# Reordering the opening section on the Vector, Scalar and Tensor engines: window-score maxima, the global-maximum pre-pass halves and the deep weight scaling

A Trainium2 kernel in raw Bass, reviewed for correctness before it was run.

## The reference

~~~python
import numpy as np
import jax
import jax.numpy as jnp
def _softmax(x, axis=-1):
    return jax.nn.softmax(x, axis=axis)
def _gelu(x):
    return jax.nn.gelu(x, approximate=True)
def _silu(x):
    return jax.nn.silu(x)
def _sigmoid(x):
    return jax.nn.sigmoid(x)
def _layernorm(x, axis=-1, eps=1e-05):
    m = jnp.mean(x, axis=axis, keepdims=True)
    v = jnp.var(x, axis=axis, keepdims=True)
    return (x - m) / jnp.sqrt(v + eps)
def _scatter_add(tgt, idx, src, axis=0):
    return tgt.at[idx].add(src)
def _segment_sum(src, seg, n):
    return jax.ops.segment_sum(src, seg, n)
kernel_name = 'mk_prb_d2_jaxref_r8_63bffe'
def setup_inputs(seed: int=0):
    np.random.seed(seed)
    _w = jnp.asarray
    def _L0_attn_setup():
        import jax, jax.numpy as jnp
        import numpy as np
        D_MODEL = 128
        N_HEADS = 16
        HEAD_DIM = D_MODEL // N_HEADS
        WINDOW = 128
        LOCAL_BLOCK = 32
        LATENT_TOKENS = 64
        LATENT_D = 32
        LATENT_HEADS = 4
        LATENT_HD = LATENT_D // LATENT_HEADS
        NEG = -1000000000.0
        def _local_attention(q, k, v):
            B, H, S, hd = q.shape
            bs = min(S, max(WINDOW, LOCAL_BLOCK))
            nb = S // bs
            w = WINDOW
            L = bs + w - 1
            k_pad = jnp.pad(k, ((0, 0), (0, 0), (w - 1, 0), (0, 0)))
            v_pad = jnp.pad(v, ((0, 0), (0, 0), (w - 1, 0), (0, 0)))
            starts = jnp.arange(nb) * bs
            idx = starts[:, None] + jnp.arange(L)[None, :]
            kb = k_pad[:, :, idx]
            vb = v_pad[:, :, idx]
            qb = q.reshape(B, H, nb, bs, hd)
            q_pos = starts[:, None] + jnp.arange(bs)[None, :]
            k_gpos = starts[:, None] + jnp.arange(L)[None, :] - (w - 1)
            dist = q_pos[:, :, None] - k_gpos[:, None, :]
            allowed = (dist > 0) & (dist <= w) & (k_gpos[:, None, :] >= 0)
            scale = 1.0 / np.sqrt(hd)
            scores = jnp.einsum('bhnqd,bhnkd->bhnqk', qb, kb) * scale
            scores = jnp.where(allowed, scores, NEG)
            attn = jax.nn.softmax(scores, axis=-1)
            attn = jnp.where(allowed.any(-1)[None, None, :, :, None], attn, 0.0)
            out = jnp.einsum('bhnqk,bhnkd->bhnqd', attn, vb)
            return out.reshape(B, H, S, hd)
        key = jax.random.key(seed)
        ks = jax.random.split(key, 14)
        B, S = (2, 512)
        s = 0.02
        f32 = jnp.float32
        return {'x': jax.random.normal(ks[0], (B, S, D_MODEL), f32), 'qkv_w': jax.random.normal(ks[1], (D_MODEL, 3 * D_MODEL), f32) * s, 'qkv_b': jnp.zeros((3 * D_MODEL,), f32), 'rq_w': jax.random.normal(ks[2], (D_MODEL, LATENT_D), f32) * s, 'rq_b': jnp.zeros((LATENT_D,), f32), 'rkv_w': jax.random.normal(ks[3], (D_MODEL, 2 * LATENT_D), f32) * s, 'rkv_b': jnp.zeros((2 * LATENT_D,), f32), 'rout_w': jax.random.normal(ks[4], (LATENT_D, D_MODEL), f32) * s, 'rout_b': jnp.zeros((D_MODEL,), f32), 'out_w': jax.random.normal(ks[5], (D_MODEL, D_MODEL), f32) * s, 'out_b': jnp.zeros((D_MODEL,), f32), 'gl_w': jax.random.normal(ks[6], (HEAD_DIM, 1), f32) * s, 'gr_w': jax.random.normal(ks[7], (HEAD_DIM, 1), f32) * s}
    _L0_attn_in = _L0_attn_setup()
    def _L0_ffn_setup():
        import jax, jax.numpy as jnp
        import numpy as np
        LN_EPS = 0.001
        EPS = 1e-05
        QB = 128.0
        def ste_round(x):
            return x + jax.lax.stop_gradient(jnp.round(x) - x)
        key = jax.random.key(seed)
        k1, k2 = jax.random.split(key)
        x = jax.random.normal(k1, (4, 1024, 128), dtype=jnp.float32)
        weight = jax.random.normal(k2, (128, 128), dtype=jnp.float32) * 0.02
        ln_gamma = jnp.ones((128,), dtype=jnp.float32)
        ln_beta = jnp.zeros((128,), dtype=jnp.float32)
        return {'x': x, 'weight': weight, 'ln_gamma': ln_gamma, 'ln_beta': ln_beta}
    _L0_ffn_in = _L0_ffn_setup()
    def _L1_attn_setup():
        import jax, jax.numpy as jnp
        import numpy as np
        B, T, C, H = (4, 128, 128, 16)
        D = C // H
        def _expmap0_split(u):
            mink = -u[..., :1] ** 2 + jnp.sum(u[..., 1:] ** 2, axis=-1, keepdims=True)
            nomin = jnp.sqrt(jnp.maximum(mink, 1e-08))
            time = jnp.cosh(nomin)
            space = jnp.sinh(nomin) * u[..., 1:] / nomin
            return (time, space)
        key = jax.random.key(seed)
        ks = jax.random.split(key, 6)
        s = 1.0 / np.sqrt(C)
        return {'x': jax.random.normal(ks[0], (B, T, C), jnp.float32), 'W_qkv': jax.random.normal(ks[1], (C, 3 * C), jnp.float32) * s, 'b_qkv': jnp.zeros((3 * C,), jnp.float32), 'W_out': jax.random.normal(ks[2], (C, C), jnp.float32) * s, 'b_out': jnp.zeros((C,), jnp.float32), 'w_sur': jax.random.normal(ks[3], (C,), jnp.float32) * s, 'b_sur': jnp.zeros((), jnp.float32), 'threshold': jnp.float32(0.5)}
    _L1_attn_in = _L1_attn_setup()
    def _L1_ffn_setup():
        import jax, jax.numpy as jnp
        import numpy as np
        D_IN, D_HID = (128, 512)
        def _ternary(key, shape):
            return jax.random.randint(key, shape, -1, 2).astype(jnp.float32)
        def _tlin(x, w, s):
            return jnp.einsum('bsi,oi->bso', x, w) * s
        key = jax.random.key(seed)
        ks = jax.random.split(key, 12)
        inv = lambda fan: 1.0 / np.sqrt(fan).astype(np.float32)
        return {'x': jax.random.normal(ks[0], (4, 256, D_IN), dtype=jnp.float32), 'w1_w': _ternary(ks[1], (D_HID, D_IN)), 'w1_s': jax.random.uniform(ks[2], (D_HID,), dtype=jnp.float32) * inv(D_IN), 'w2_w': _ternary(ks[3], (D_HID, D_IN)), 'w2_s': jax.random.uniform(ks[4], (D_HID,), dtype=jnp.float32) * inv(D_IN), 'h1_w': _ternary(ks[5], (D_HID, D_HID)), 'h1_s': jax.random.uniform(ks[6], (D_HID,), dtype=jnp.float32) * inv(D_HID), 'h2_w': _ternary(ks[7], (D_HID, D_HID)), 'h2_s': jax.random.uniform(ks[8], (D_HID,), dtype=jnp.float32) * inv(D_HID), 'w3_w': _ternary(ks[9], (D_IN, D_HID)), 'w3_s': jax.random.uniform(ks[10], (D_IN,), dtype=jnp.float32) * inv(D_HID)}
    _L1_ffn_in = _L1_ffn_setup()
    _d = {'L0_attn_x': _L0_attn_in['x'], 'L0_attn_qkv_w': _L0_attn_in['qkv_w'], 'L0_attn_qkv_b': _L0_attn_in['qkv_b'], 'L0_attn_rq_w': _L0_attn_in['rq_w'], 'L0_attn_rq_b': _L0_attn_in['rq_b'], 'L0_attn_rkv_w': _L0_attn_in['rkv_w'], 'L0_attn_rkv_b': _L0_attn_in['rkv_b'], 'L0_attn_rout_w': _L0_attn_in['rout_w'], 'L0_attn_rout_b': _L0_attn_in['rout_b'], 'L0_attn_out_w': _L0_attn_in['out_w'], 'L0_attn_out_b': _L0_attn_in['out_b'], 'L0_attn_gl_w': _L0_attn_in['gl_w'], 'L0_attn_gr_w': _L0_attn_in['gr_w'], 'L0_ffn_weight': _L0_ffn_in['weight'], 'L0_ffn_ln_gamma': _L0_ffn_in['ln_gamma'], 'L0_ffn_ln_beta': _L0_ffn_in['ln_beta'], 'L1_attn_W_qkv': _L1_attn_in['W_qkv'], 'L1_attn_b_qkv': _L1_attn_in['b_qkv'], 'L1_attn_W_out': _L1_attn_in['W_out'], 'L1_attn_b_out': _L1_attn_in['b_out'], 'L1_attn_w_sur': _L1_attn_in['w_sur'], 'L1_attn_b_sur': _L1_attn_in['b_sur'], 'L1_attn_threshold': _L1_attn_in['threshold'], 'L1_ffn_w1_w': _L1_ffn_in['w1_w'], 'L1_ffn_w1_s': _L1_ffn_in['w1_s'], 'L1_ffn_w2_w': _L1_ffn_in['w2_w'], 'L1_ffn_w2_s': _L1_ffn_in['w2_s'], 'L1_ffn_h1_w': _L1_ffn_in['h1_w'], 'L1_ffn_h1_s': _L1_ffn_in['h1_s'], 'L1_ffn_h2_w': _L1_ffn_in['h2_w'], 'L1_ffn_h2_s': _L1_ffn_in['h2_s'], 'L1_ffn_w3_w': _L1_ffn_in['w3_w'], 'L1_ffn_w3_s': _L1_ffn_in['w3_s']}
    _x0 = _d['L0_attn_x']
    _d['L0_attn_x'] = jax.random.normal(jax.random.fold_in(jax.random.key(seed), 1), (32, 256, 128), dtype=_x0.dtype)
    del _x0
    return _d
def reference(L0_attn_x, L0_attn_qkv_w, L0_attn_qkv_b, L0_attn_rq_w, L0_attn_rq_b, L0_attn_rkv_w, L0_attn_rkv_b, L0_attn_rout_w, L0_attn_rout_b, L0_attn_out_w, L0_attn_out_b, L0_attn_gl_w, L0_attn_gr_w, L0_ffn_weight, L0_ffn_ln_gamma, L0_ffn_ln_beta, L1_attn_W_qkv, L1_attn_b_qkv, L1_attn_W_out, L1_attn_b_out, L1_attn_w_sur, L1_attn_b_sur, L1_attn_threshold, L1_ffn_w1_w, L1_ffn_w1_s, L1_ffn_w2_w, L1_ffn_w2_s, L1_ffn_h1_w, L1_ffn_h1_s, L1_ffn_h2_w, L1_ffn_h2_s, L1_ffn_w3_w, L1_ffn_w3_s):
    def _L0_attn_ref(x, qkv_w, qkv_b, rq_w, rq_b, rkv_w, rkv_b, rout_w, rout_b, out_w, out_b, gl_w, gr_w):
        import jax, jax.numpy as jnp
        import numpy as np
        D_MODEL = 128
        N_HEADS = 16
        HEAD_DIM = D_MODEL // N_HEADS
        WINDOW = 128
        LOCAL_BLOCK = 32
        LATENT_TOKENS = 64
        LATENT_D = 32
        LATENT_HEADS = 4
        LATENT_HD = LATENT_D // LATENT_HEADS
        NEG = -1000000000.0
        def _local_attention(q, k, v):
            B, H, S, hd = q.shape
            bs = min(S, max(WINDOW, LOCAL_BLOCK))
            nb = S // bs
            w = WINDOW
            L = bs + w - 1
            k_pad = jnp.pad(k, ((0, 0), (0, 0), (w - 1, 0), (0, 0)))
            v_pad = jnp.pad(v, ((0, 0), (0, 0), (w - 1, 0), (0, 0)))
            starts = jnp.arange(nb) * bs
            idx = starts[:, None] + jnp.arange(L)[None, :]
            kb = k_pad[:, :, idx]
            vb = v_pad[:, :, idx]
            qb = q.reshape(B, H, nb, bs, hd)
            q_pos = starts[:, None] + jnp.arange(bs)[None, :]
            k_gpos = starts[:, None] + jnp.arange(L)[None, :] - (w - 1)
            dist = q_pos[:, :, None] - k_gpos[:, None, :]
            allowed = (dist > 0) & (dist <= w) & (k_gpos[:, None, :] >= 0)
            scale = 1.0 / np.sqrt(hd)
            scores = jnp.einsum('bhnqd,bhnkd->bhnqk', qb, kb) * scale
            scores = jnp.where(allowed, scores, NEG)
            attn = jax.nn.softmax(scores, axis=-1)
            attn = jnp.where(allowed.any(-1)[None, None, :, :, None], attn, 0.0)
            out = jnp.einsum('bhnqk,bhnkd->bhnqd', attn, vb)
            return out.reshape(B, H, S, hd)
        B, S, D = x.shape
        qkv = x @ qkv_w + qkv_b
        q, k, v = jnp.split(qkv, 3, axis=-1)
        def heads(t):
            return t.reshape(B, S, N_HEADS, HEAD_DIM).transpose(0, 2, 1, 3)
        local = _local_attention(heads(q), heads(k), heads(v))
        chunk = -(-S // min(LATENT_TOKENS, S))
        nlat = S // chunk
        pooled = x.reshape(B, nlat, chunk, D).mean(axis=2)
        chunk_ids = jnp.arange(S) // chunk
        rq = (x @ rq_w + rq_b).reshape(B, S, LATENT_HEADS, LATENT_HD).transpose(0, 2, 1, 3)
        rkv = pooled @ rkv_w + rkv_b
        rk, rv = jnp.split(rkv, 2, axis=-1)
        rk = rk.reshape(B, nlat, LATENT_HEADS, LATENT_HD).transpose(0, 2, 1, 3)
        rv = rv.reshape(B, nlat, LATENT_HEADS, LATENT_HD).transpose(0, 2, 1, 3)
        lscale = 1.0 / np.sqrt(LATENT_HD)
        lscores = jnp.einsum('bhsd,bhld->bhsl', rq, rk) * lscale
        lat_allowed = jnp.arange(nlat)[None, :] < chunk_ids[:, None]
        lscores = jnp.where(lat_allowed[None, None], lscores, NEG)
        lattn = jax.nn.softmax(lscores, axis=-1)
        lattn = jnp.where(lat_allowed.any(-1)[None, None, :, None], lattn, 0.0)
        lat_out = jnp.einsum('bhsl,bhld->bhsd', lattn, rv)
        lat_out = lat_out.transpose(0, 2, 1, 3).reshape(B, S, LATENT_D)
        remote = lat_out @ rout_w + rout_b
        remote_h = remote.reshape(B, S, N_HEADS, HEAD_DIM).transpose(0, 2, 1, 3)
        gate = jax.nn.sigmoid(local @ gl_w + remote_h @ gr_w)
        mixed = gate * local + (1.0 - gate) * remote_h
        mixed = mixed.transpose(0, 2, 1, 3).reshape(B, S, D)
        return mixed @ out_w + out_b
    def _L0_ffn_ref(x, weight, ln_gamma, ln_beta):
        import jax, jax.numpy as jnp
        import numpy as np
        LN_EPS = 0.001
        EPS = 1e-05
        QB = 128.0
        def ste_round(x):
            return x + jax.lax.stop_gradient(jnp.round(x) - x)
        mu = jnp.mean(x, axis=-1, keepdims=True)
        var = jnp.var(x, axis=-1, keepdims=True)
        xn = (x - mu) * jax.lax.rsqrt(var + LN_EPS) * ln_gamma + ln_beta
        beta = jnp.mean(jnp.abs(weight))
        w_q = jnp.clip(ste_round(weight / (beta + EPS)), -1.0, 1.0)
        gamma = jnp.max(jnp.abs(xn))
        xq = jnp.clip(xn * QB / gamma, -QB + EPS, QB - EPS)
        y = jnp.einsum('bsd,du->bsu', xq, w_q)
        return y * (gamma * beta / QB)
    def _L1_attn_ref(x, W_qkv, b_qkv, W_out, b_out, w_sur, b_sur, threshold):
        import jax, jax.numpy as jnp
        import numpy as np
        B, T, C, H = (4, 128, 128, 16)
        D = C // H
        def _expmap0_split(u):
            mink = -u[..., :1] ** 2 + jnp.sum(u[..., 1:] ** 2, axis=-1, keepdims=True)
            nomin = jnp.sqrt(jnp.maximum(mink, 1e-08))
            time = jnp.cosh(nomin)
            space = jnp.sinh(nomin) * u[..., 1:] / nomin
            return (time, space)
        Bx, Tx, Cx = x.shape
        importance = jax.nn.sigmoid(jnp.einsum('btc,c->bt', x, w_sur) + b_sur)
        spikes = (importance > threshold).astype(x.dtype)
        spike_mask = spikes[:, None, :, None]
        qkv = x @ W_qkv + b_qkv
        qkv = qkv.reshape(Bx, Tx, 3, H, D).transpose(2, 0, 3, 1, 4)
        q, k, v = (qkv[0], qkv[1], qkv[2])
        tq, sq = _expmap0_split(q)
        tk, sk = _expmap0_split(k)
        neg_inner = jnp.einsum('bhie,bhje->bhij', tq, tk) - jnp.einsum('bhid,bhjd->bhij', sq, sk)
        dist = jnp.arccosh(jnp.maximum(neg_inner, 1.0 + 1e-07))
        scores = -dist ** 2 / np.sqrt(D)
        causal = jnp.tril(jnp.ones((Tx, Tx), dtype=bool))
        scores = jnp.where(causal[None, None], scores, -jnp.inf)
        attn = jax.nn.softmax(scores, axis=-1) * spike_mask
        y = jnp.einsum('bhij,bhjd->bhid', attn, v)
        y = y.transpose(0, 2, 1, 3).reshape(Bx, Tx, Cx)
        return y @ W_out + b_out
    def _L1_ffn_ref(x, w1_w, w1_s, w2_w, w2_s, h1_w, h1_s, h2_w, h2_s, w3_w, w3_s):
        import jax, jax.numpy as jnp
        import numpy as np
        D_IN, D_HID = (128, 512)
        def _ternary(key, shape):
            return jax.random.randint(key, shape, -1, 2).astype(jnp.float32)
        def _tlin(x, w, s):
            return jnp.einsum('bsi,oi->bso', x, w) * s
        h = jax.nn.silu(_tlin(x, w1_w, w1_s)) * _tlin(x, w2_w, w2_s)
        h = jax.nn.gelu(_tlin(h, h1_w, h1_s), approximate=False)
        h = jax.nn.gelu(_tlin(h, h2_w, h2_s), approximate=False)
        return _tlin(h, w3_w, w3_s)
    x = L0_attn_x
    xn = _layernorm(x, axis=-1)
    x = x + _L0_attn_ref(xn, L0_attn_qkv_w, L0_attn_qkv_b, L0_attn_rq_w, L0_attn_rq_b, L0_attn_rkv_w, L0_attn_rkv_b, L0_attn_rout_w, L0_attn_rout_b, L0_attn_out_w, L0_attn_out_b, L0_attn_gl_w, L0_attn_gr_w) + _L0_ffn_ref(xn, L0_ffn_weight, L0_ffn_ln_gamma, L0_ffn_ln_beta)
    xn = _layernorm(x, axis=-1)
    x = x + _L1_attn_ref(xn, L1_attn_W_qkv, L1_attn_b_qkv, L1_attn_W_out, L1_attn_b_out, L1_attn_w_sur, L1_attn_b_sur, L1_attn_threshold) + _L1_ffn_ref(xn, L1_ffn_w1_w, L1_ffn_w1_s, L1_ffn_w2_w, L1_ffn_w2_s, L1_ffn_h1_w, L1_ffn_h1_s, L1_ffn_h2_w, L1_ffn_h2_s, L1_ffn_w3_w, L1_ffn_w3_s)
    return x
_drawn_inputs = setup_inputs
def setup_inputs(seed=0):
    import zlib
    import numpy as np
    out = dict(_drawn_inputs(seed))
    spreads = {'L0_attn_qkv_b': (0.0, 0.1),
     'L0_attn_rq_b': (0.0, 0.1),
     'L0_attn_rkv_b': (0.0, 0.1),
     'L0_attn_rout_b': (0.0, 0.1),
     'L0_attn_out_b': (0.0, 0.1),
     'L0_ffn_ln_gamma': (1.0, 0.2),
     'L0_ffn_ln_beta': (0.0, 0.1),
     'L1_attn_b_qkv': (0.0, 0.1),
     'L1_attn_b_out': (0.0, 0.1)}
    factors = {}
    for name, (base, spread) in spreads.items():
        noise = np.random.default_rng([zlib.crc32(name.encode()), seed]).standard_normal(out[name].shape)
        drawn = base * np.exp(spread * noise) if base else spread * noise
        out[name] = jnp.asarray(drawn.astype(out[name].dtype))
    for name, factor in factors.items():
        out[name] = (out[name] * factor).astype(out[name].dtype)
    return out
~~~

## The kernel before

This version passed the check below.

Parts that the change does not touch are left out, as marked.

~~~python
from contextlib import ExitStack
import numpy as np
import concourse.bass as bass
from concourse import mybir
F32 = mybir.dt.float32
BF16 = mybir.dt.bfloat16
I32 = mybir.dt.int32
ALU = mybir.AluOpType
ACT = mybir.ActivationFunctionType
AX_X = mybir.AxisListType.X
P = 128
NB, T, D = 32, 256, 128
BLK = T // P
H, HD = 16, 8
HP = H // 2
NLAT, LH, LD = 64, 4, 32
POOL = T // NLAT
HID = 512
HC = HID // P
BANK = 512
VC = HD + 2
QW = P // 2
SPAN = T - QW
SLOTS = [(0, 0), (0, 1), (0, 2), (1, 0), (1, 1), (1, 2), (2, 0), (2, 1)]
MLO = 32
BIG = 1e30
SCALE = float(1.0 / np.sqrt(HD))
LN_EPS, FFN_LN_EPS, FFN_EPS, QB = 1e-5, 1e-3, 1e-5, 128.0
MIN_COSH = float(np.float32(1.0 + 1e-7))
PRE = 16
PRE_CHUNKS = NB * T // (P * PRE)
HALVES = ((0, 0), (0, 1), (1, 0), (1, 1), (2, 0), (2, 1), (3, 1), (3, 0))
BY_VECTOR = 6
SCOLS = H * T + H * P
UNIT = 2 * BANK
UNITS = SCOLS // UNIT
def shape_constants():
# ... lines 38 to 46 left out
    c["win0"] = np.tile(neg(first), (1, 4)).astype(bf)
    both = np.concatenate([neg(prev), neg(own)], 1)
    c["win1"] = np.concatenate([np.tile(both[:, a * QW:a * QW + SPAN], (1, 2)) for a in range(2)], 1).astype(bf)
    c["cau0"] = np.tile(-neg(k <= q), (1, 4)).astype(bf)
# ... lines 51 to 53 left out
    c["lat_mask"] = np.tile(neg((lat[None, :] < chunk) | ((chunk == 0) & (lat[None, :] == 0))), (1, LH)).astype(np.float32)
# ... lines 55 to 67 left out
    c["lat_least"] = np.tile(np.where(np.arange(T) < POOL, 3e38, 0.5).astype(np.float32), (2 * LD, 1))
# ... lines 69 to 85 left out
QUANTISE, CLOSING = 1, NB - 1
LAG = {"norm": -1, "first": 0, "middle": 1, "last": 2, "end": 3, "out": 4}
# ... lines 88 to 94 left out
PHASES = pipeline_phases()
# ... lines 96 to 129 left out
DVE_LINKS = {"norm": 2, "first": 2, "middle": 28, "last": 1, "end": 5}
def bc(ap, shape):
    return ap.to_broadcast(list(shape))
def build(nc, A, out):
    ctx = ExitStack()
    with ctx:
        def sb(name, shape, dt=F32):
            return ctx.enter_context(nc.sbuf_tensor(name, list(shape), dt))
        def sem(name):
            return ctx.enter_context(nc.semaphore(name))
# ... lines 140 to 169 left out
        KEEP = PRE_CHUNKS // 2 * PRE * D
# ... lines 171 to 220 left out
        NV = BLK * 2 * H
# ... lines 222 to 231 left out
        scr = nc.dram_tensor("scr", [2, 2, P, len(SLOTS), T], BF16, kind="Internal").ap()
        pu = ctx.enter_context(nc.psum_tensor("pu", [P, 2, UNIT], F32))
        pav = ctx.enter_context(nc.psum_tensor("pav", [P, 2 * BANK], F32))
        pm = ctx.enter_context(nc.psum_tensor("pm", [P, 2, BANK], F32))
        N, F, M, L, E, O = "norm", "first", "middle", "last", "end", "out"
        EXP_ORDER, WINDOW_ORDER = (5, 1, 0, 2, 4, 3), (5, 1, 0, 2, 4, 3)
        uses = lambda stage, names: [(stage, n) for n in names]
        U0_USES = uses("early", ["z0", "z2", "z3"]) + uses(M, ["exp1", "exp2"]) + uses(L, ["min2"]) + uses(M, ["avT0"]) + uses(L, ["min3", "min4"]) + uses(E, ["sub3", "sub5"]) + uses(L, ["min5"]) + uses(F, ["max2", "max4"]) + uses(M, ["f1_2"]) + uses("late", ["z7"])
        U1_USES = uses("early", ["z1"]) + uses(L, ["min0"]) + uses(M, ["exp0", "exp4"]) + uses(E, ["f3", "sub2", "sub4"]) + uses(F, ["max1"]) + uses(L, ["f2"]) + uses("late", ["z4", "z5"])
        AV_USES = uses(M, ["exp5"]) + uses(L, ["min1"]) + uses(M, ["exp3", "av0"]) + uses(E, ["sub0", "sub1"]) + uses(F, ["max0"]) + uses(E, ["av1", "avT1"]) + uses(F, ["max3", "max5"]) + uses(M, ["f1_0"]) + uses("late", ["z6"])
        MISC_USES = [uses(F, ["xT"]) + uses(F, ["qk"]) + uses("weights", ["extremes"]) + uses(E, ["mT1"]) + uses(M, ["mixT"]) + uses(F, ["v"]) + uses(M, ["qkv1a"]) + uses(M, ["embT"]) + uses(E, ["y1"]) + uses(F, ["mT"]),
                     uses(O, ["yffn"]) + uses(M, ["lexp", "lo", "rem", "y0", "x1T", "qkv1b"]) + uses(F, ["rqkv"]) + uses(E, ["yT"]) + uses(F, ["lmax"])]
        CLOSING_USES = {
            "unit0": [(0, "exp1"), (0, "exp2"), (0, "exp3"), (0, "min3"), (0, "sub0"), (0, "sub1"), (0, "sub3"), (0, "f2"), (0, "f1_0"), (0, "max5"), (0, "avT1"), (1, "min0"), (1, "exp1"), (1, "exp0"), (1, "min2"), (1, "sub1"), (1, "f2"), (1, "f1_0"), (2, "min1"), (2, "sub2"), (2, "sub5"), (2, "av1"), (2, "avT1"), (2, "min5"), (3, "sub1"), (3, "sub4")],
            "unit1": [(0, "min0"), (0, "exp0"), (0, "exp4"), (0, "av0"), (0, "f3"), (0, "sub2"), (0, "max1"), (0, "max3"), (0, "sub5"), (0, "max4"), (0, "f1_2"), (1, "f3"), (1, "exp4"), (1, "av0"), (1, "avT0"), (1, "sub2"), (1, "min4"), (1, "sub4"), (1, "min5"), (2, "f3"), (2, "sub1"), (2, "sub4"), (2, "min2"), (2, "f2"), (3, "f3"), (3, "sub3"), (3, "avT1")],
            "av": [(0, "exp5"), (0, "min1"), (0, "min2"), (0, "avT0"), (0, "min4"), (0, "max0"), (0, "max2"), (0, "sub4"), (0, "min5"), (0, "av1"), (1, "exp5"), (1, "min1"), (1, "exp2"), (1, "exp3"), (1, "sub0"), (1, "min3"), (1, "sub3"), (1, "sub5"), (1, "av1"), (1, "avT1"), (1, "f1_2"), (2, "min0"), (2, "sub0"), (2, "sub3"), (2, "min3"), (2, "min4"), (3, "sub0"), (3, "sub2"), (3, "sub5"), (3, "av1")],
            "misc0": [(0, "yffn"), (0, "qk"), (0, "mixT"), (0, "embT"), (0, "v"), (0, "mT"), (0, "yT"), (0, "y1"), (1, "lexp"), (1, "mT1"), (1, "x1T"), (1, "qkv1a"), (1, "embT"), (1, "yT"), (1, "y1"), (2, "yffn"), (3, "yffn"), (3, "yT"), (3, "y1")],
            "misc1": [(0, "xT"), (0, "lexp"), (0, "lo"), (0, "rem"), (0, "mT1"), (0, "y0"), (0, "x1T"), (0, "qkv1a"), (0, "qkv1b"), (0, "rqkv"), (0, "lmax"), (1, "yffn"), (1, "lo"), (1, "rem"), (1, "mixT"), (1, "y0"), (1, "qkv1b"), (2, "mT1"), (2, "yT"), (2, "y1"), (3, "mT1"), (4, "yffn")]}
        def buffer(name, ap, users):
# ... lines 251 to 280 left out
        squares_ready, shift_hi = sig("squares_ready"), [sig("shift_hi0"), sig("shift_hi1")]
        masked0, av0_half = sig("masked0", UNITS), sig("av0_half")
        glog_ready, gexp_ready = sig("glog_ready"), sig("gexp_ready")
        mixed_ready = sig("mixed_ready")
# ... lines 285 to 289 left out
        zmin_ready, zsr_ready, zsum_ready, zln_ready = (sig(n) for n in ("zmin_ready", "zsr_ready", "zsum_ready", "zln_ready"))
        sqrt_done, ln_done, exp1_done = sig("sqrt_done", UNITS), sig("ln_done", UNITS), sig("exp1_done")
        sum_done = sig("sum_done", UNITS)
        hid3_ready, xatt_ready, vst_ready = sig("hid3_ready"), sig("xatt_ready"), sig("vst_ready")
        sq_done = sig("sq_done", UNITS)
        sil_ready, hid1_ready = sig("sil_ready", 2), sig("hid1_ready")
        out_done = sig("out_done", 1, 16, start=1)
# ... lines 297 to 367 left out
        def _(sp):
# ... lines 369 to 381 left out
            def unstack(layer, s, run):
# ... lines 383 to 387 left out
                if layer == 1 and run.last is not None:
                    unit(run, f"min{UNITS - 1}").wait_full(sp)
                    apart(sp)
                half = P // 2
# ... lines 392 to 403 left out
            def stack_maxima(run, f):
                for part in range(2):
                    if part == 0:
                        sp.wait_ge(shift_hi[0].sem, shift_hi[0].at(f))
                    else:
                        misc(run, "mT").wait_drained(sp)
                    apart(sp)
                    for e in range(2):
# ... lines 412 to 415 left out
            def iteration(run):
# ... lines 417 to 430 left out
                if f:
                    stack_maxima(run, f)
            def opening(begin, run):
                load_x(begin.norm.index())
                for dst, src in early:
                    sp.dma_start(dst, src).then_inc(early_in, 16)
# ... lines 437 to 466 left out
        def _(dve):
            V = nc.vector
# ... lines 469 to 496 left out
            def chunk_moments(c):
# ... lines 498 to 503 left out
                last.then_inc(pre_var, 1)
            def half_normed(n):
                c, k = HALVES[n]
                dve.wait_ge(pre_scale, c + 1)
# ... lines 508 to 510 left out
                last.then_inc(last_normed, 1)
            def half_most(u, n):
                u.wait_drained(dve)
                V.tensor_reduce(out=most[:, n:n + 1], in_=by_channel[n % 2], axis=AX_X, op=ALU.max, apply_absolute_value=True).then_inc(most_taken, 1)
            def most_of_all():
                dve.wait_ge(most_taken, len(HALVES))
                pre(V.tensor_reduce(out=gcol[:], in_=most, axis=AX_X, op=ALU.max))
                V.tensor_copy(wr, bc(gcol[:], [P, P])).then_inc(cols_ready, 1)
            def deep_weights(n):
                dve.wait_ge(deep_in[n], 2 * 16)
                w, scale = ((h1t, r3), (h2t, r4))[n]
# ... lines 522 to 578 left out
            def heads_reduced(u, n, blocks, op, negate):
# ... lines 580 to 583 left out
                return V.tensor_reduce(out=dst, in_=u.ap.rearrange("p (h k) -> p h k", k=width), axis=AX_X, op=op, negate=negate)
            def window_maxima(run, n):
                u = unit(run, f"max{n}")
                if n < 2:
# ... lines 588 to 627 left out
            def latent_weights_t(run):
                u = misc(run, "lexp")
                u.wait_full(dve)
                V.tensor_copy(prob_l[:].rearrange("p a q -> p (a q)"), u.ap).then_inc(u.free, 1)
            def shift_lo(run, name, layer, s):
                u, rows = misc(run, name), H
                dve.wait_ge(shift_hi[layer].sem, shift_hi[layer].at(s))
# ... lines 635 to 730 left out
            def clamp_minima(run):
                unit(run, f"min{UNITS - 1}").wait_drained(dve)
                V.tensor_scalar(zmin[:], zmin[:], MIN_COSH, None, ALU.max).then_inc(zmin_ready.sem, 1)
            def clamp_cosh(run, n):
# ... lines 735 to 769 left out
            def iteration(run):
# ... lines 771 to 796 left out
                if e:
                    shift_lo(run, "mT1", 1, e)
                if m:
                    remote_bias(run)
# ... lines 801 to 817 left out
                    last_weights()
                if f:
                    values0(run, f)
                if l:
                    heads_reduced(unit(run, "min4"), 4, zblocks, ALU.min, False)
                    importance(l, link[L])
                    clamp_cosh(run, 4)
                if m:
                    projected1(run, 0, "qkv1a")
                    projected1(run, 1, "qkv1b")
                    minkowski(run, m, link[M])
                    sinh_series(m, link[M])
                    embedding(m, link[M])
                if f:
                    window_maxima(run, 0)
                    window_maxima(run, 1)
                if m:
                    split1(m, link[M])
                if l:
                    heads_reduced(unit(run, "min5"), 5, zblocks, ALU.min, False)
                    clamp_cosh(run, 5)
                if e:
                    spiked_norm(avuse(run, "avT1"), y1, link[E])
                if f:
                    window_maxima(run, 2)
                    latent_projections(run, f)
                if l:
                    clamp_minima(run)
                if a:
                    dve.wait_ge(x_in.sem, x_in.at(a))
                    moments(st, mv, ve, x, LN_EPS, var0, link[N])
                if f:
                    window_maxima(run, 3)
                if e:
                    attention_out(run, e)
                if f:
                    window_maxima(run, 4)
                    window_maxima(run, 5)
                    shift_lo(run, "mT", 0, f)
                    latent_maxima(run, link[F])
                if m:
                    gate_values(run, m, "f1_0", (0, 1), link[M])
                    gated(run, "f1_0", (0, 1))
                    gate_values(run, m, "f1_2", (2, 3), link[M])
                    gated(run, "f1_2", (2, 3))
                for one in link.values():
                    one.end()
            def opening(begin, run):
                a, f = run.norm, run.first
                of_norm = lambda r: Links(dve, dve_link[N], r.norm)
                link = Links(dve, dve_link[F], f)
                dve.wait_ge(x_in.sem, x_in.at(begin.norm))
                moments(st, mv, ve, x, LN_EPS, var0, of_norm(begin))
                value_weights()
                chunk_moments(0)
                chunk_moments(1)
                pool_tokens(run, f, link)
                chunk_moments(2)
                dve.wait_ge(zeros_set, 3)
                values0(run, f)
                chunk_moments(3)
                half_most(unit(begin, "z0"), 0)
                latent_gates()
                latent_projections(run, f)
                half_most(unit(begin, "z1"), 1)
                half_normed(BY_VECTOR)
                latent_maxima(run, link)
                half_most(unit(begin, "z2"), 2)
                window_maxima(run, 0)
                window_maxima(run, 1)
                dve.wait_ge(x_in.sem, x_in.at(a))
                moments(st, mv, ve, x, LN_EPS, var0, of_norm(run))
                window_maxima(run, 2)
                window_maxima(run, 3)
                window_maxima(run, 4)
                window_maxima(run, 5)
                half_most(unit(begin, "z3"), 3)
                half_most(unit(run, "z4"), 4)
                shift_lo(run, "mT", 0, f)
                deep_weights(0)
                for n in (5, 6, 7):
                    half_most(unit(run, f"z{n}"), n)
                most_of_all()
                deep_weights(1)
            opening(*opening_runs)
            def closing(r0, r1, r2, r3, r4):
                k0, k1, k2, k3, k4 = (links_of(dve, dve_link, r) for r in (r0, r1, r2, r3, r4))
                zblocks = [zmin[:, 0:H], zmin[:, H:2 * H]]
                heads_reduced(unit(r0, "min0"), 0, zblocks, ALU.min, False)
                clamp_cosh(r0, 0)
                latent_weights_t(r0)
                output(r0, r0.out)
                heads_reduced(unit(r0, "min1"), 1, zblocks, ALU.min, False)
                clamp_cosh(r0, 1)
                latent_norm(r0, k0[M])
                heads_reduced(unit(r0, "min2"), 2, zblocks, ALU.min, False)
                clamp_cosh(r0, 2)
                remote_bias(r0)
                attended(r0, r0.middle, 0)
                attended(r0, r0.middle, 1)
                heads_reduced(unit(r0, "min3"), 3, zblocks, ALU.min, False)
                gate_logits(avuse(r0, "avT0"), r0.middle, k0[M])
                gated_norm(avuse(r0, "avT0"))
                mix(r0.middle, k0[M])
                clamp_cosh(r0, 3)
                square_log(r0.end, 0)
                shift_lo(r0, "mT1", 1, r0.end)
                square_log(r0.end, 1)
                square_log(r0.end, 2)
                layer0_out(r0, r0.middle)
                moments(st1, mv1, ve1, x1, LN_EPS, var1, k0[M])
                square_log(r0.end, 3)
                heads_reduced(unit(r0, "min4"), 4, zblocks, ALU.min, False)
                normed1(r0, r0.middle)
                clamp_cosh(r0, 4)
                square_log(r0.end, 4)
                spikes(r0.end, k0[E])
                window_maxima(r0, 0)
                projected1(r0, 0, "qkv1a")
                importance(r0.last, k0[L])
                square_log(r0.end, 5)
                window_maxima(r0, 1)
                projected1(r0, 1, "qkv1b")
                window_maxima(r0, 2)
                window_maxima(r0, 3)
                minkowski(r0, r0.middle, k0[M])
                sinh_series(r0.middle, k0[M])
                embedding(r0.middle, k0[M])
                pool_tokens(r0, r0.first, k0[F])
                window_maxima(r0, 4)
                split1(r0.middle, k0[M])
                heads_reduced(unit(r0, "min5"), 5, zblocks, ALU.min, False)
                clamp_cosh(r0, 5)
                clamp_minima(r0)
                latent_projections(r0, r0.first)
                gate_values(r0, r0.middle, "f1_0", (0, 1), k0[M])
                gated(r0, "f1_0", (0, 1))
                values0(r0, r0.first)
                window_maxima(r0, 5)
                latent_maxima(r0, k0[F])
                shift_lo(r0, "mT", 0, r0.first)
                spiked_norm(avuse(r0, "avT1"), y1, k0[E])
                gate_values(r0, r0.middle, "f1_2", (2, 3), k0[M])
                gated(r0, "f1_2", (2, 3))
                attention_out(r0, r0.end)
                heads_reduced(unit(r1, "min0"), 0, zblocks, ALU.min, False)
                clamp_cosh(r1, 0)
                square_log(r1.end, 0)
                spikes(r1.end, k1[E])
# ... lines 967 to 975 left out
                attended(r1, r1.middle, 0)
                shift_lo(r1, "mT1", 1, r1.end)
                attended(r1, r1.middle, 1)
                remote_bias(r1)
# ... lines 980 to 1005 left out
                spikes(r2.end, k2[E])
                shift_lo(r2, "mT1", 1, r2.end)
                output(r2, r2.out)
                gate_values(r1, r1.middle, "f1_0", (0, 1), k1[M])
# ... lines 1010 to 1031 left out
                attention_out(r2, r2.end)
                shift_lo(r3, "mT1", 1, r3.end)
                square_log(r3.end, 0)
                square_log(r3.end, 1)
# ... lines 1036 to 1050 left out
        def _(pool):
            G = nc.gpsimd
# ... lines 1053 to 1162 left out
            def iteration(run):
# ... lines 1164 to 1206 left out
                for one in link.values():
                    one.end()
            def opening(begin, run):
                a, f = run.norm, run.first
                of_norm = lambda r: Links(pool, pool_link[N], r.norm)
                power(rs, ve, var0, rstd0, begin.norm)
                normed(begin, begin.norm)
                power_again(begin.norm, of_norm(begin))
                normed_again(begin.norm)
                chunk_scales(0)
                split0(f, Links(pool, pool_link[F], f))
# ... lines 1218 to 1286 left out
        def _(act):
            S = nc.scalar
            act.wait_ge(zeros_set, 1)
            zeros = lambda shape: bc(zero[:], shape)
            def clear(n):
# ... lines 1292 to 1297 left out
                S.activation(v_st[n][:].rearrange("p k h c -> p (k h) c")[:, :, HD], bc(minus1[:], [P, BLK * H]), ACT.Copy, scale=-1.0).then_inc(zeros_set, 1)
            def half_normed(n):
                c, k = HALVES[n]
                act.wait_ge(pre_scale, c + 1)
# ... lines 1302 to 1310 left out
            LOG_EXP, SQRT, GELU = "natural_log_exp_and_others", "sqrt_and_others", "gelu_and_others"
# ... lines 1312 to 1331 left out
            def copied(u, dst, src):
                u.wait_full(act)
                S.activation(dst, src, ACT.Copy).then_inc(u.free, 1)
            def shift_part(run, name, layer):
                u, rows = misc(run, name), H
                u.wait_full(act)
# ... lines 1338 to 1402 left out
            def weights1(run, n):
# ... lines 1404 to 1413 left out
                S.activation(dst, u.ap.rearrange("p (h c) -> p h c", c=width), ACT.Exp, scale=-4.0 * SCALE).then_inc(u.free, 1)
                if n == UNITS - 1:
                    u.wait_drained(act)
                    act.sem_inc(exp1_done.sem, 1)
            def iteration(run):
# ... lines 1419 to 1440 left out
                if e:
                    log(e, 1)
                    shift_part(run, "mT1", 1)
                    log(e, 2)
                    square_log(e, 0)
# ... lines 1446 to 1459 left out
                if m:
                    copied(misc(run, "x1T"), xn1_t[:], misc(run, "x1T").ap[:, 0:T])
                if e:
                    square_log(e, 4)
                    square_log(e, 5)
                if l:
                    importance_exp(l)
                if e:
                    weights1(run, 1)
                    weights1(run, 2)
                    weights1(run, 3)
                if m:
                    norm_exps(m, link[M])
                if e:
                    weights1(run, 4)
                    weights1(run, 5)
                if m:
                    operands1(run, m)
                if l:
                    root(run, l, 0)
                if e:
                    copied(avuse(run, "av1"), o_t[:], avuse(run, "av1").ap.rearrange("p (v t) -> p v t", v=2)[:, :, 0:T])
                if l:
                    root(run, l, 1)
                    root(run, l, 2)
                    root(run, l, 3)
                if e:
                    copied(misc(run, "yT"), out_t[:], misc(run, "yT").ap[:, 0:T])
                if l:
                    root(run, l, 4)
                    root(run, l, 5)
                if f:
                    shift_part(run, "mT", 0)
                if l:
                    minima_root(l)
                S.preload_act_table_set(GELU)
                if l:
                    gelu_of(unit(run, "f2"), hid2)
                if m:
                    tanh(run, m, "f1_0", (0, 1))
                if e:
                    unit(run, "f3").wait_drained(act)
                    gelu(hid3, hid3_ready)
                if m:
                    tanh(run, m, "f1_2", (2, 3))
                for one in link.values():
                    one.end()
            def opening(begin, run):
                f = run.first
                clear(0)
                act.wait_ge(early_in, 16 * len(early))
                transposes0(run, f, xa_first)
                operands0(run, f)
                clear(1)
                half_normed(0)
                half_normed(1)
                half_scaled(unit(begin, "z0"), 0)
                half_normed(2)
                half_scaled(unit(begin, "z1"), 1)
                half_normed(3)
                half_scaled(unit(begin, "z2"), 2)
                half_normed(4)
                half_normed(5)
                half_scaled(unit(begin, "z3"), 3)
                half_normed(7)
                half_scaled(unit(run, "z4"), 4)
                shift_part(run, "mT", 0)
                half_scaled(unit(run, "z5"), 5)
                half_scaled(unit(run, "z6"), 6)
                half_scaled(unit(run, "z7"), 7)
            opening(*opening_runs)
            def closing(r0, r1, r2, r3, r4):
                k0, k1, k2, k3, k4 = (links_of(act, act_link, r) for r in (r0, r1, r2, r3, r4))
                S.preload_act_table_set(LOG_EXP)
                latent_weights(r0, r0.middle)
                transposes0(r0, r0.first, xa_t[:])
                weights0(r0, 5)
                weights0(r0, 1)
                weights0(r0, 0)
                weights0(r0, 2)
                weights0(r0, 4)
                weights0(r0, 3)
                operands0(r0, r0.first)
                log(r0.end, 0)
                log(r0.end, 1)
                minima_log(r0.end)
                log(r0.end, 2)
                gate_exp(r0.middle)
                shift_part(r0, "mT1", 1)
                log(r0.end, 3)
                copied(misc(r0, "mixT"), out_t[:], misc(r0, "mixT").ap[:, 0:T])
                log(r0.end, 4)
                log(r0.end, 5)
                weights1(r0, 0)
                copied(unit(r0, "f3"), hid3[:].rearrange("p c t -> p (c t)"), unit(r0, "f3").ap)
                weights1(r0, 1)
                weights1(r0, 2)
                weights1(r0, 3)
                copied(misc(r0, "x1T"), xn1_t[:], misc(r0, "x1T").ap[:, 0:T])
                S.preload_act_table_set(SQRT)
                root(r0, r0.last, 0)
                root(r0, r0.last, 1)
                root(r0, r0.last, 2)
                S.preload_act_table_set(LOG_EXP)
                importance_exp(r0.last)
                weights1(r0, 4)
                norm_exps(r0.middle, k0[M])
                weights1(r0, 5)
                S.preload_act_table_set(GELU)
                unit(r0, "f3").wait_drained(act)
                gelu(hid3, hid3_ready)
                operands1(r0, r0.middle)
                gelu_of(unit(r0, "f2"), hid2)
                tanh(r0, r0.middle, "f1_0", (0, 1))
                tanh(r0, r0.middle, "f1_2", (2, 3))
                S.preload_act_table_set(SQRT)
                minima_root(r0.last)
                copied(avuse(r0, "av1"), o_t[:], avuse(r0, "av1").ap.rearrange("p (v t) -> p v t", v=2)[:, :, 0:T])
                root(r0, r0.last, 3)
                shift_part(r0, "mT", 0)
                root(r0, r0.last, 4)
                copied(misc(r0, "yT"), out_t[:], misc(r0, "yT").ap[:, 0:T])
                root(r0, r0.last, 5)
                S.preload_act_table_set(LOG_EXP)
                latent_weights(r1, r1.middle)
                log(r1.end, 0)
                log(r1.end, 1)
                log(r1.end, 2)
                weights0(r1, 5)
                weights0(r1, 1)
                weights0(r1, 0)
                minima_log(r1.end)
# ... lines 1592 to 1595 left out
                log(r1.end, 3)
                shift_part(r1, "mT1", 1)
                log(r1.end, 4)
                log(r1.end, 5)
# ... lines 1600 to 1630 left out
                tanh(r1, r1.middle, "f1_2", (2, 3))
                shift_part(r2, "mT1", 1)
                S.preload_act_table_set(SQRT)
                root(r1, r1.last, 4)
# ... lines 1635 to 1665 left out
                log(r3.end, 0)
                shift_part(r3, "mT1", 1)
                log(r3.end, 1)
                copied(unit(r3, "f3"), hid3[:].rearrange("p c t -> p (c t)"), unit(r3, "f3").ap)
# ... lines 1670 to 1690 left out
        def _(pe):
            PE = nc.tensor
# ... lines 1693 to 1810 left out
            def latent_scores(run, m):
# ... lines 1812 to 1816 left out
                last.then_inc(u.full, 1)
            def half_t(u, n):
                if n == BY_VECTOR:
                    pe.wait_ge(last_normed, 1)
                else:
# ... lines 1822 to 1907 left out
            def iteration(run):
# ... lines 1909 to 1989 left out
                if m:
                    pe.wait_ge(emb_ready.sem, emb_ready.at(m))
                    transposed(misc(run, "embT"), [emb[:, 0, 0:D], emb[:, 1, 0:D], emb[:, 0, D:2 * D], emb[:, 1, D:2 * D]])
                if l:
                    scores_by_query(unit(run, "min5"), 1, 5, (cau0,))
                if e:
                    pe.wait_ge(vst_ready.sem, vst_ready.at(e))
                    pe.wait_ge(exp1_done.sem, exp1_done.at(e))
                    attend(avuse(run, "av1"), 1, 0)
                    attend(avuse(run, "av1"), 1, 1)
                if l:
                    pe.wait_ge(hid1_ready.sem, hid1_ready.at(l))
                    feed(unit(run, "f2"), h1t, hid1, 0)
                if e:
                    attended_t(avuse(run, "av1"), avuse(run, "avT1"))
                if f:
                    window_scores(unit(run, "max2"), 2)
                if l:
                    feed(unit(run, "f2"), h1t, hid1, 1)
                if f:
                    window_scores(unit(run, "max3"), 3)
                    window_scores(unit(run, "max4"), 4)
                if e:
                    outputs_t(run)
                if l:
                    feed(unit(run, "f2"), h1t, hid1, 2)
                if e:
                    output(run)
                if f:
                    window_scores(unit(run, "max5"), 5)
                if l:
                    feed(unit(run, "f2"), h1t, hid1, 3)
                if f:
                    unit(run, "max5").wait_drained(pe)
                    maxima_t(misc(run, "mT"), 0)
                    latent_scores(run, f)
                if m:
                    feed1(run, unit(run, "f1_0"), 0, (0, 1))
                    feed1(run, unit(run, "f1_0"), 1, (0, 1))
                    feed1(run, unit(run, "f1_2"), 2, (2, 3))
                    feed1(run, unit(run, "f1_2"), 3, (2, 3))
            def opening(begin, run):
                f = run.first
                pe.wait_ge(early_in, 16 * len(early))
                pe.wait_ge(xf_ready.sem, xf_ready.at(f))
                transposed(misc(run, "xT"), [xn[:, 0, :], xn[:, 1, :], xf[:, 0, :], xf[:, 1, :]])
                project0(run)
                pe.wait_ge(values_set, 1)
                project_values0(run)
                half_t(unit(begin, "z0"), 0)
                half_t(unit(begin, "z1"), 1)
                pe.wait_ge(first_in, 16 * len(first))
                project_latent(run, f)
                half_t(unit(begin, "z2"), 2)
                latent_scores(run, f)
                pe.wait_ge(ones_in, 2 * 16)
                pe.wait_ge(stacked[0].sem, stacked[0].at(f))
                scores_by_query(unit(run, "max0"), 0, 0, (win0,))
                scores_by_query(unit(run, "max1"), 0, 1, (win0,))
                half_t(unit(begin, "z3"), 3)
                window_scores(unit(run, "max2"), 2)
                half_t(unit(run, "z4"), 4)
                window_scores(unit(run, "max3"), 3)
                window_scores(unit(run, "max4"), 4)
                window_scores(unit(run, "max5"), 5)
                half_t(unit(run, "z5"), 5)
                unit(run, "max5").wait_drained(pe)
                maxima_t(misc(run, "mT"), 0)
                half_t(unit(run, "z6"), 6)
                half_t(unit(run, "z7"), 7)
            opening(*opening_runs)
            def closing(r0, r1, r2, r3, r4):
                pe.wait_ge(stacked[1].sem, stacked[1].at(r0.last))
                scores_by_query(unit(r0, "min0"), 1, 0, (cau0,))
                pe.wait_ge(xf_ready.sem, xf_ready.at(r0.first))
                transposed(misc(r0, "xT"), [xn[:, 0, :], xn[:, 1, :], xf[:, 0, :], xf[:, 1, :]])
                pe.wait_ge(m_stacked.sem, m_stacked.at(r0.middle))
                scores_by_key(unit(r0, "exp5"), 5)
                pe.wait_ge(hid3_ready.sem, hid3_ready.at(r0.out))
                feed_out(r0, 0)
                feed_out(r0, 1)
                scores_by_key(unit(r0, "exp1"), 1)
                latent_weights_t(r0, r0.middle)
                scores_by_query(unit(r0, "min1"), 1, 1, (cau0,))
                scores_by_key(unit(r0, "exp0"), 0)
                scores_by_key(unit(r0, "exp2"), 2)
                latent_attend(r0, r0.middle)
                scores_by_key(unit(r0, "exp4"), 4)
                scores_by_key(unit(r0, "exp3"), 3)
                project0(r0)
                scores_by_query(unit(r0, "min2"), 1, 2, (cau0,))
                scores_by_query(unit(r0, "min3"), 1, 3, (cau0,))
                attend(avuse(r0, "av0"), 0, 0, r0.middle)
                latent_project(r0)
                attend(avuse(r0, "av0"), 0, 1, r0.middle)
                pe.wait_ge(squares_ready.sem, squares_ready.at(r0.end))
                maxima_t(misc(r0, "mT1"), 1)
                attended_t(avuse(r0, "av0"), avuse(r0, "avT0"))
                unit(r0.before(), "f2").wait_drained(pe)
                feed(unit(r0, "f3"), h2t, hid2, 0)
                feed(unit(r0, "f3"), h2t, hid2, 1)
                mixed_t(r0, r0.middle)
                feed(unit(r0, "f3"), h2t, hid2, 2)
                scores_by_query(unit(r0, "min4"), 1, 4, (cau0,))
                layer0_out(r0, r0.middle)
                squares_by_key(r0, unit(r0, "sub0"), r0.end, 0)
                feed(unit(r0, "f3"), h2t, hid2, 3)
                squares_by_key(r0, unit(r0, "sub1"), r0.end, 1)
                squares_by_key(r0, unit(r0, "sub2"), r0.end, 2)
                squares_by_key(r0, unit(r0, "sub3"), r0.end, 3)
                pe.wait_ge(xn1_ready.sem, xn1_ready.at(r0.middle))
                transposed(misc(r0, "x1T"), [xn1[:, 0, :], xn1[:, 1, :]])
                pe.wait_ge(stacked[0].sem, stacked[0].at(r0.first))
                scores_by_query(unit(r0, "max0"), 0, 0, (win0,))
                scores_by_query(unit(r0, "max1"), 0, 1, (win0,))
                project1(r0, 0, "qkv1a")
                pe.wait_ge(hid1_ready.sem, hid1_ready.at(r0.last))
                feed(unit(r0, "f2"), h1t, hid1, 0)
                project1(r0, 1, "qkv1b")
                window_scores(unit(r0, "max2"), 2)
                feed(unit(r0, "f2"), h1t, hid1, 1)
                window_scores(unit(r0, "max3"), 3)
                squares_by_key(r0, unit(r0, "sub4"), r0.end, 4)
                squares_by_key(r0, unit(r0, "sub5"), r0.end, 5)
                feed(unit(r0, "f2"), h1t, hid1, 2)
                feed(unit(r0, "f2"), h1t, hid1, 3)
                pe.wait_ge(emb_ready.sem, emb_ready.at(r0.middle))
                transposed(misc(r0, "embT"), [emb[:, 0, 0:D], emb[:, 1, 0:D], emb[:, 0, D:2 * D], emb[:, 1, D:2 * D]])
                window_scores(unit(r0, "max4"), 4)
                scores_by_query(unit(r0, "min5"), 1, 5, (cau0,))
                project_latent(r0, r0.first)
                feed1(r0, unit(r0, "f1_2"), 2, (2, 3))
                feed1(r0, unit(r0, "f1_0"), 0, (0, 1))
                feed1(r0, unit(r0, "f1_2"), 3, (2, 3))
# ... lines 2124 to 2132 left out
                unit(r0, "max5").wait_drained(pe)
                maxima_t(misc(r0, "mT"), 0)
                pe.wait_ge(hid3_ready.sem, hid3_ready.at(r1.out))
                feed_out(r1, 0)
# ... lines 2137 to 2259 left out
_IN = ["L0_attn_x", "L0_attn_qkv_w", "L0_attn_qkv_b", "L0_attn_rq_w", "L0_attn_rq_b", "L0_attn_rkv_w", "L0_attn_rkv_b", "L0_attn_rout_w",
# ... lines 2261 to 2263 left out
_TRANSPOSED = {"w1t": "L1_ffn_w1_w", "w2t": "L1_ffn_w2_w", "h1t": "L1_ffn_h1_w", "h2t": "L1_ffn_h2_w", "w3t": "L1_ffn_w3_w"}
def kernel(**inputs):
# ... lines 2266 to 2273 left out
    for name, a in laid.items():
        arrays[f"in_{name}"] = a
        A[name] = nc.dram_tensor(f"in_{name}", list(a.shape), mybir.dt.from_np(a.dtype), kind="ExternalInput").ap()
    out = nc.dram_tensor("out_0", [NB, T, D], F32, kind="ExternalOutput").ap()
# ... lines 2278 to 2281 left out
~~~

## The change

The opening overlaps the first batch's layer-0 front end with a pre-pass over the whole input that finds the FFN's global maximum. The change gives the first batch's critical path priority. The Vector engine takes all six window maxima before the maximum of `z2` and finishes the `mT` shift before that of `z3`, and the Scalar and Tensor engines handle `mT` ahead of `z4` and `z5` respectively. Both `deep_weights` calls go to the end of the Vector opening, since their results are needed only in later runs.

~~~diff
--- before.py
+++ after.py
@@ -879,26 +879,24 @@
                 half_most(unit(begin, "z0"), 0)
                 latent_gates()
                 latent_projections(run, f)
                 half_most(unit(begin, "z1"), 1)
-                half_normed(BY_VECTOR)
                 latent_maxima(run, link)
-                half_most(unit(begin, "z2"), 2)
                 window_maxima(run, 0)
                 window_maxima(run, 1)
+                half_normed(BY_VECTOR)
                 dve.wait_ge(x_in.sem, x_in.at(a))
                 moments(st, mv, ve, x, LN_EPS, var0, of_norm(run))
-                window_maxima(run, 2)
-                window_maxima(run, 3)
-                window_maxima(run, 4)
-                window_maxima(run, 5)
+                for n in range(2, UNITS):
+                    window_maxima(run, n)
+                half_most(unit(begin, "z2"), 2)
+                shift_lo(run, "mT", 0, f)
                 half_most(unit(begin, "z3"), 3)
                 half_most(unit(run, "z4"), 4)
-                shift_lo(run, "mT", 0, f)
-                deep_weights(0)
                 for n in (5, 6, 7):
                     half_most(unit(run, f"z{n}"), n)
                 most_of_all()
+                deep_weights(0)
                 deep_weights(1)
             opening(*opening_runs)
             def closing(r0, r1, r2, r3, r4):
                 k0, k1, k2, k3, k4 = (links_of(dve, dve_link, r) for r in (r0, r1, r2, r3, r4))
@@ -1521,10 +1519,10 @@
                 half_normed(4)
                 half_normed(5)
                 half_scaled(unit(begin, "z3"), 3)
                 half_normed(7)
+                shift_part(run, "mT", 0)
                 half_scaled(unit(run, "z4"), 4)
-                shift_part(run, "mT", 0)
                 half_scaled(unit(run, "z5"), 5)
                 half_scaled(unit(run, "z6"), 6)
                 half_scaled(unit(run, "z7"), 7)
             opening(*opening_runs)
@@ -2051,11 +2049,11 @@
                 half_t(unit(run, "z4"), 4)
                 window_scores(unit(run, "max3"), 3)
                 window_scores(unit(run, "max4"), 4)
                 window_scores(unit(run, "max5"), 5)
-                half_t(unit(run, "z5"), 5)
                 unit(run, "max5").wait_drained(pe)
                 maxima_t(misc(run, "mT"), 0)
+                half_t(unit(run, "z5"), 5)
                 half_t(unit(run, "z6"), 6)
                 half_t(unit(run, "z7"), 7)
             opening(*opening_runs)
             def closing(r0, r1, r2, r3, r4):
~~~

## The check

The check is the build for the chip, then a run in the instruction-level simulator with its race detector on. The run must end, and the outputs must be finite and agree with the reference within bounds. The ways it can end:

A. it passes
B. a data race: two accesses to the same memory (SBUF, PSUM or DRAM) that nothing orders, a PSUM bank conflict among them
C. a semaphore race: a wait that different increments can meet, or an increment or clear that is not ordered with a wait and can change what the wait sees
D. deadlock or hang: instructions wait on each other for ever, whether the build finds the cycle, the simulator stops, or the run times out
E. NaN or inf turns up in an output or on the way
F. wrong values: finite, but they differ from the reference by more than the check allows
G. a read of memory that was never written or still holds another tile's data, or an access out of bounds
H. the build refuses the kernel: no space, an operand or instruction that the hardware rules do not allow, or a check of the builder such as low-precision accumulation
I. the chip stops the program with an error

## The review, before the run

No arithmetic, shape or address changes. What can break is a cyclic wait, a buffer refilled too early, or an ordering that an old position supplied by accident.

**PSUM use order.** The use lists give these opening sequences:
- unit0: z0, z2, z3, max2, max4, z7.
- unit1: z1, max1, z4, z5.
- av: max0, max3, max5, z6.
- misc0 ends with mT.

The new Tensor order moves only `half_t(unit(run, "z5"), 5)` behind `maxima_t`. z5 is in unit1 and mT in misc0, so each buffer keeps its order and its full and free counts.

**Deadlock trace.**
- z2 needs z0 drained, and z3 needs z2 drained. Both drains are Scalar `half_scaled` calls.
- `by_channel[n % 2]` has two slots, so `half_scaled(2)` needs one maximum taken and `half_scaled(3)` needs two. `half_most` for z0 and z1 still precedes all window maxima on Vector.
- max2 therefore gets unit0 without `half_most` of z2.
- z4 needs max1 drained, max3 needs max0, max4 needs max2 and max5 needs max3. Vector supplies all of these in order.
- After max5 drains, Tensor writes mT. Scalar reaches `shift_part` after `half_normed(7)` without needing z4 scaled. Vector takes z2 and then `shift_lo`.
- `half_scaled(4)` needs three maxima (z0, z1, z2), all taken by then. z5 needs z4 drained, which now follows mT on both engines.
- `half_scaled(5)`, `(6)` and `(7)` need four, five and six maxima. Vector takes z3, z4 and z5 in that order.
- z6 needs max5 drained and `last_normed`. z7 needs max4 drained.
- `most_of_all` waits for eight, and eight `half_most` calls precede it.

**Least trusted place.** The wait inside `half_scaled` is not shown. A threshold of n instead of n-1 would make `half_scaled(3)` wait for z2's maximum. That maximum now follows `window_maxima` 2, which needs max2, which needs z3 drained, and the loop closes. Two slots make n-1 the natural threshold.

**`by_channel` contents.** z2's value stays in slot 0 longer, but the next writer is `half_scaled(4)`, the same slot guard that z3's value already needed for slot 1. Waiting for z2's drain after later increments of unit0's counter is safe. Each later use waits for the earlier one, and the old code did the same for z3.

**`half_normed(BY_VECTOR)`.** It still follows `chunk_moments(3)`, waits `pre_scale`, and precedes both `moments(run)` and z6. Its only shown consumer is `half_t` for n = 6, through `last_normed`. If the Pool engine's fourth `chunk_scales` needed this run's `moments`, the old code would also have stuck.

**mT chain.** Tensor waits for max5 drained, `shift_lo` waits `shift_hi`, and `stack_maxima` waits `shift_hi` and mT drained. These edges are unchanged.

**`deep_weights(0)`.** It keeps its `deep_in` wait and now sits beside `deep_weights(1)`. Its weight h1t is first read by `feed` for f2 in the "last" stage, two runs later and behind `hid1_ready`. The remaining doubt is whether r3's space is reused early. The old position put it before z5's maximum, and hence before Scalar's z7. That edge is gone, but r4 never had it.

**Links and counts.** `pool_tokens` then `latent_maxima` keep their order on the "first" link, and the "norm" moments keep theirs. `UNITS` is 6144 / 1024 = 6, so `range(2, UNITS)` covers 2 to 5 exactly once. No call is lost or doubled.

**Other checks.** There are no new operands, so no new build-rule cases. Every maximum column is written before `most_of_all` reads it. Values are the same.

Chances: A 88, B 4, C 1, D 4, E 0.5, F 1, G 0.5, H 0.5, I 0.5.

Forecast: A

## The result

The version passed the check.

## An earlier try

An earlier version of this change deadlocked:

~~~text
DeadlockException: Deadlock detected!
simulate(): machine quiescent with 34 timeline(s) still parked — deadlock:
  core 0 I-123: parked on SemWait { wait: SyncWait { sync_type: semaphore, id: 159, ant_name: Some("shift_hi0"), wait_mode: sem_ge_imm, wait_value: Some(1), wait_reg: None }, receive_overhead_ns: 0 }
  core 0 I-2520: parked on SemWait { wait: SyncWait { sync_type: semaphore, id: 105, ant_name: Some("av_free"), wait_mode: sem_ge_imm, wait_value: Some(6), wait_reg: None }, receive_overhead_ns: 8 }
  core 0 I-3294: parked on SemWait { wait: SyncWait { sync_type: semaphore, id: 106, ant_name: Some("misc0_full"), wait_mode: sem_ge_imm, wait_value: Some(4), wait_reg: None }, receive_overhead_ns: 8 }
  core 0 I-3296: parked on DeviceAcquire { device: Engine { engine: Activation, component: WAIT_STAGE }, role: OTHER, parts: DeviceParts { mask: 65535, mode: 0 } }
  core 0 I-4442: parked on DeviceAcquire { device: Engine { engine: PE, component: WAIT_STAGE }, role: OTHER, parts: DeviceParts { mask: 65535, mode: 0 } }
[cut]
~~~

From that version to this one:

~~~diff
--- before.py
+++ after.py
@@ -2044,21 +2044,21 @@
                 pe.wait_ge(stacked[0].sem, stacked[0].at(f))
                 scores_by_query(unit(run, "max0"), 0, 0, (win0,))
                 scores_by_query(unit(run, "max1"), 0, 1, (win0,))
                 half_t(unit(begin, "z3"), 3)
                 window_scores(unit(run, "max2"), 2)
                 half_t(unit(run, "z4"), 4)
                 window_scores(unit(run, "max3"), 3)
                 window_scores(unit(run, "max4"), 4)
                 window_scores(unit(run, "max5"), 5)
-                half_t(unit(run, "z5"), 5)
                 unit(run, "max5").wait_drained(pe)
                 maxima_t(misc(run, "mT"), 0)
+                half_t(unit(run, "z5"), 5)
                 half_t(unit(run, "z6"), 6)
                 half_t(unit(run, "z7"), 7)
             opening(*opening_runs)
             def closing(r0, r1, r2, r3, r4):
                 pe.wait_ge(stacked[1].sem, stacked[1].at(r0.last))
                 scores_by_query(unit(r0, "min0"), 1, 0, (cau0,))
                 pe.wait_ge(xf_ready.sem, xf_ready.at(r0.first))
                 transposed(misc(r0, "xT"), [xn[:, 0, :], xn[:, 1, :], xf[:, 0, :], xf[:, 1, :]])
                 pe.wait_ge(m_stacked.sem, m_stacked.at(r0.middle))
~~~

## Which parts matter

Each of these was run through the same check:

- the change without its part at lines 883 to 897 (from `half_normed(BY_VECTOR)`) of the kernel before: passed the check
- the change without its part at lines 901 to 901 (from `deep_weights(1)`) of the kernel before: gave wrong values ("output 0 (32, 256, 128): relative error 1.946e-01 (under 2e-2 is asked for); farthest at (17, 97, 76): 1.6167161464691162 for -0.25356221199035645")
- the change without its part at lines 1525 to 1526 (from `half_scaled(unit(run, "z4"), 4)`) of the kernel before: passed the check

## Why

**Filling `mT` before `z5` on the Tensor engine.** This is the part the evidence decides. The earlier try differs from the passing version only in that `half_t(unit(run, "z5"), 5)` stood before the `max5` drain and `maxima_t`.

The code order in that try was:
- Tensor: `z4`, `max3`, `max4`, `max5`, `z5`, then `maxima_t(misc(run, "mT"), 0)`.
- Scalar: `half_normed(7)`, `shift_part(run, "mT", 0)`, then `half_scaled(unit(run, "z4"), 4)`.
- `U1_USES` ends with `uses("late", ["z4", "z5"])`, so `z5` may fill unit1 only after `z4` is drained.

Tensor at `z5` therefore waited for Scalar's `half_scaled` of `z4`. That call stood behind `shift_part`, which does `u.wait_full(act)` on `mT`. `mT` is filled by `maxima_t`, which stood behind `z5`.

The printed wait `misc0_full` for 4 fits Scalar at `shift_part`, and the `shift_hi0` wait looks downstream of it, though the increment stands in lines left out. With `maxima_t` ahead of `z5`, Tensor reaches `mT` without needing `z4` scaled, and the cycle is gone.

**The change without Scalar's move.** Without the part at 1525 to 1526, Scalar scales `z4` before `mT`, and the run passed. With two `by_channel` slots, `half_scaled` of `z4` should need `z2`'s maximum taken (its wait is not shown). Vector takes that before `shift_lo`. So Scalar's move needs Tensor's, but Tensor's does not need Scalar's.

**`z2`'s maximum behind `window_maxima`.** `by_channel[n % 2]` has two slots. If `half_scaled` of `z3` had to wait for `z2`'s maximum, the new order would close a loop. That maximum follows `window_maxima` 2, `max2` follows `z3` in unit0, and `z3` is drained by `half_scaled`. The run ended, so the left-out wait is not that strict. The race detector was also silent about a slot being refilled too early. The variant without the part at 883 to 897, which keeps Vector's old order there, also passed.

**`half_normed(BY_VECTOR)`.** Its shown consumer is `half_t` for 6, which waits `last_normed`. On Tensor that call follows `maxima_t`, and Vector gets there without it.

**`deep_weights(0)`.** It must be removed at line 897 and added again before line 901. Without the second part it is never called, and the run gave relative error 1.946e-01. That fits `h1t` without its `h1_s` factor. It did not hang, so no wait that matters hung on this call.

By the printed line ranges, the variant without the first part calls it twice, and that passed. This does not prove that a second call is harmless. A rough estimate from the input scales (not run) puts the layer-1 FFN's share of the output near 0.003. A weight scaled twice would shrink that share and could stay under 2e-2. The same estimate with `h1t` unscaled gives about 0.2, near the measured error.

**Not settled.** The excerpt does not tie the `av_free` wait to an engine, and it prints no unit1 wait. The body of `half_scaled` and the last line of `deep_weights` are left out. Whether the new order is faster was not shown.

## On a chip

The Trainium skill ("VectorE: DVE Perf Modes") notes a trn2 bug in which dense completion increments from one engine can deadlock another, and it advises spacing them. Nothing shown says that the simulator models this, so a run on a chip is still open on that point, as is any gain in time.

## The review in hindsight

The forecast was right. The deciding step was "z5 needs z4 drained, which now follows mT on both engines". It compares the order on Scalar and on Tensor for the same pair, and that pair is the one that deadlocked in the earlier try.

The place it trusted least was the threshold inside `half_scaled`. The loop it drew there is real for a stricter threshold, and the pass rules that threshold out.

One thing stopped short. The review shows that the new order works, but not that Scalar's move depends on Tensor's. Asking what happens if only Scalar puts `shift_part` before `z4` would have found the cycle from `U1_USES` and the old Tensor order. It would also have shown that the Tensor line must not be lost while Scalar's move stays.

The count "No call is lost or doubled" was correct, and the run that removed `deep_weights(0)` without adding it again shows how much rests on it.

## What to carry to other kernels

When work on a shared buffer moves ahead on one in-order engine, list what it now stands in front of. Then check that the engine which fills it does not need any of that first. Here Scalar could take `mT` before `z4` only because Tensor filled `mT` before `z5`.

When a call is moved, count its occurrences after the edit: a lost scaling call showed only as wrong values, with no hang.
